# A change to a kernel

A Trainium2 kernel in raw Bass. Each change is traced through the code before it is run; then its result is given, and at the end why.

## The inputs

From the reference program:

~~~python
kernel_name = 'mk_vit_tower_d2_tok_img1024_r4_d8ce14'
~~~

The reference program's inputs, by name, type and shape:

~~~text
x: float32 [16, 3, 96, 96]
L0_tok_W_lin: float32 [256, 768]
L0_tok_b_lin: float32 [256]
L0_tok_class_token: float32 [1, 1, 256]
L0_tok_position_embeddings: float32 [1, 37, 256]
L0_attn_w_q: float32 [256, 1024]
L0_attn_w_k: float32 [256, 1024]
L0_attn_w_v: float32 [256, 1024]
L0_attn_w_o: float32 [1024, 256]
L0_attn_rel_bias_table: float32 [32, 16]
L0_ffn_router_w: float32 [7, 256]
L0_ffn_w_gate: float32 [7, 256, 1024]
L0_ffn_w_up: float32 [7, 256, 1024]
L0_ffn_w_down: float32 [7, 1024, 256]
L0_ffn_sw_gate: float32 [1, 256, 1024]
L0_ffn_sw_up: float32 [1, 256, 1024]
L0_ffn_sw_down: float32 [1, 1024, 256]
L1_attn_W_delta: float32 [256, 256]
L1_attn_b_delta: float32 [256]
L1_attn_W_value: float32 [256, 256]
L1_attn_b_value: float32 [256]
L1_ffn_W_r: float32 [256, 256]
L1_ffn_W_k: float32 [256, 256]
L1_ffn_W_v: float32 [256, 256]
L1_ffn_mu_r: float32 [256]
L1_ffn_mu_k: float32 [256]
~~~

## The kernel

This version passes the check below. Parts that the changes do not touch are left out, as marked.

~~~python
import math
from contextlib import ExitStack
import numpy as np
import concourse.bass as bass
from concourse import mybir
F32 = mybir.dt.float32
F32R = mybir.dt.float32r
ACT = mybir.ActivationFunctionType
ALU = mybir.AluOpType
AX = mybir.AxisListType
P = 128
B = 16
# ... lines 13 to 16 left out
N = B * T
D = 256
KD = D // P
FP = 3 * PATCH * PATCH
KF = FP // P
HEADS = 16
DH = 64
INNER = HEADS * DH
HP = INNER // P
HID = 1024
KH = HID // P
E = 7
NX = E + 1
C = 2
NC = N // C
BC = B // C
NPC = BC * NP
PAIRS = B // 2
# ... lines 35 to 40 stand in the diff
SLOTS = 256
ST = SLOTS // P
W1 = KD * HID
BUCKETS = 32
EPS = 1e-5
MC = [(0, 0), (1, 0), (0, 1), (1, 1)]
# ... lines 47 to 57 stand in the diff
YLAST = E * SLOTS
# ... lines 59 to 65 stand in the diff
            return ctx.enter_context(nc.sbuf_tensor(name, [P, cols], dt))
        def sem(name):
            return ctx.enter_context(nc.semaphore(name))
        ws = sb("w_stage", 3 * W1)
        vreg = sb("v_region", PAIRS * INNER)
        hT = sb("hT", KD * N)
        xnf = sb("xn_f32", KD * NT)
        xc = sb("x_centred", KD * N)
        sq = sb("x_squared", KD * N)
        rstd = sb("rstd", N)
        eps = sb("eps", 1)
# ... lines 77 to 80 left out
        bias = sb("bias_pair", HEADS * T2)
        stat = sb("softmax_stats", 3 * 3 * 8)
        pb = sb("params", PB)
        cb = sb("consts", CB)
        tb = sb("bias_table", HEADS)
        ones = sb("ones_over_d", P)
        zero = sb("zeros", P)
        small = sb("small", 24)
        wh = sb("w_hi", 3 * W1, F32R)
        wl = sb("w_lo", 3 * W1, F32R)
        cr = sb("c_region", 2 * HP * N, F32R)
        xh = sb("xn_hi", KD * NT, F32R)
        xl = sb("xn_lo", KD * NT, F32R)
        ps = ctx.enter_context(nc.psum_tensor("ps", [P, 8, 512], F32))
# ... lines 95 to 108 left out
        G = KD * SLOTS
        r0 = 2 * KH * SLOTS
        def xg(e):
            o = 2 * KH * SLOTS + (e % 2) * 2 * G
            return cr[:, o:o + G], cr[:, o + G:o + 2 * G]
# ... lines 114 to 121 stand in the diff
        rx = TT * D
        xt_f, x_rows = vreg[:, 0:rx], vreg[:, rx:rx + E * G]
        l1_s = vreg[:, rx:rx + L1W]
        cbc = vreg[:, 0:E * N]
# ... lines 126 to 135 stand in the diff
        def last_part(i):
            if i < 4:
                return wh[:, L1AT[i]:L1AT[i] + KD * D], wl[:, L1AT[i]:L1AT[i] + KD * D]
            x_h, x_l = xg(NX)
            return x_h[:, 0:KD * D], x_l[:, 0:KD * D]
        tmp = [vreg[:, o:o + KD * N] for o in [L1W + k * KD * N for k in range(4)] + [0, KD * N]]
# ... lines 142 to 148 stand in the diff
        XT = [(0, 4, 7, 0), (4, 8, 7, 0), (8, 10, 6, 0)]
        assert XT[-1][1] == TT * KD
        LG0, POS0, CNT0 = 0, 48, 96
        count_i = ctx.enter_context(nc.sbuf_tensor("count_i", [P, 1], mybir.dt.int32))
        row_i = ctx.enter_context(nc.sbuf_tensor("row_i", [P, 3 * TT], mybir.dt.uint32))
        s = {n: sem(n) for n in (
            "d_par d_const d_table d_l1 d_out "
            "const_set pad_set mask_set bias_mm bias_ev d_bias tok_hi tok_lo tok_mm cls_set h_ready "
# ... lines 157 to 163 stand in the diff
            "up_lo dn0_hi dn0_lo gu_mm silu_ok gate_mul "
            "weighted cbe_set hid_hi hid_lo dn_mm moe_mm l1_hi l1_lo ra_mm ra_sig "
            "mix_mul mix_ok mix_hi mix_lo mixr_lo rk_mm r_sig k_relu k_sq k_hi k_lo vv_mm gated out_ok out0_ok").split()}
        d_patch = [sem(f"d_patch{i}") for i in range(3)]
        d_w = [sem(f"d_w{i}") for i in range(3)]
        w_hi = [sem(f"w_hi{i}") for i in range(3)]
        w_lo = [sem(f"w_lo{i}") for i in range(3)]
        HALVES = ("g0", "u0", "g1", "u1")
        PARTS = HALVES + ("dn",)
        d_e = {n: sem(f"d_{n}") for n in PARTS}
        hi_e = {n: sem(f"hi_{n}") for n in PARTS}
        lo_e = {n: sem(f"lo_{n}") for n in PARTS}
# ... lines 176 to 178 left out
        def bank(k, cols=512, off=0):
            return ps[:, k, off:off + cols]
        def chunk(a, c, width=N):
            return pat(a, c * NC, [width, KD], [1, NC])
        def piece(a, n, rows=KH):
# ... lines 184 to 190 left out
        def v_bank(pair, n):
            return 2 * (pair % 2) + n if pair < PPC else 2 + n
# ... lines 193 to 201 stand in the diff
            for i in range(3):
                for o, x, n in ((wlin_s, w_lin, KF * D // 3), (patch_s, patches, PW // 3)):
                    sp.dma_start(o[:, i * n:(i + 1) * n], x[:, i * n:(i + 1) * n]).then_inc(d_patch[i], 16)
            sp.dma_start(pb[:], par).then_inc(s["d_par"], 16)
            sp.dma_start(cb[:], const).then_inc(s["d_const"], 16)
            sp.dma_start(tb[0:BUCKETS, :], table).then_inc(s["d_table"], 16)
            def part(p):
                return ws[:, p * W1:(p + 1) * W1]
# ... lines 210 to 217 stand in the diff
            sp.wait_ge(s["mask_set"], 1)
            for b2 in range(2):
                sp.dma_start(pat(bias[b2 * T:(b2 + 1) * T, :], b2 * T, [T2, HEADS], [1, T]),
                             bias_q[0:T, :].rearrange("p (h k) -> p h k", h=HEADS)).then_inc(s["d_bias"], 16)
            sp.dma_start(xrows[0:E * SLOTS, :].rearrange("(p r) n -> p (r n)", p=P).rearrange("p (a b) -> p a b", b=P),
                         pat(zero[:], 0, [0, E * SLOTS * D // P // P], [1, P])).then_inc(s["d_zero"], 16)
            sp.dma_start(yrows[YLAST - SLOTS:YLAST, :].rearrange("(p r) n -> p (r n)", p=P).rearrange("p (a b) -> p a b", b=P),
                         pat(zero[:], 0, [0, SLOTS * D // P // P], [1, P])).then_inc(s["d_zero"], 16)
            sp.dma_start(yrows[ZROW:ZROW + P, :].rearrange("p (a b) -> p a b", b=P),
                         pat(zero[:], 0, [0, D // P], [1, P])).then_inc(s["d_zero"], 16)
            def load(n, e, rows=KH):
                x = e % NX
                if n == "dn":
                    sp.dma_start(piece(ws, n, rows).rearrange("p (k n) -> p k n", k=rows),
                                 w_down[x].rearrange("(k p) n -> p k n", p=P)[:, 0:rows, :]).then_inc(d_e[n], 16)
                else:
                    w, j = (w_gate if n[0] == "g" else w_up), int(n[1])
                    sp.dma_start(piece(ws, n),
                                 w[x].rearrange("(k p) n -> p k n", p=P)[:, :, j * (HID // 2):(j + 1) * (HID // 2)]
                                 ).then_inc(d_e[n], 16)
            def reload(n, e, rows=KH):
# ... lines 239 to 244 stand in the diff
            load("u0", 0)
            load("g1", 0)
            load("u1", 0)
            sp.wait_ge(w_lo[2], 2)
# ... lines 249 to 252 left out
            sp.wait_ge(s["d_rows"], 16 * 2 * TT)
            sp.dma_start(x_rows[:, 0:G].rearrange("p (s n) -> p s n", s=ST),
                         xrows[0:SLOTS, :].rearrange("(s p) n -> p s n", p=P)).then_inc(s["d_x1"], 16)
            sp.dma_start(x_rows[:, G:E * G].rearrange("p (s n) -> p s n", n=D),
                         xrows[SLOTS:E * SLOTS, :].rearrange("(s p) n -> p s n", p=P)).then_inc(s["d_x2"], 16)
# ... lines 258 to 269 left out
            for c in range(C):
                if c == 0:
                    sp.wait_ge(s["out0_ok"], 1)
                else:
                    sp.wait_ge(s["out_ok"], KD)
                sp.dma_start(out.rearrange("(m p) n -> p m n", p=P)[:, :, c * NC:(c + 1) * NC],
                             chunk(tmp[5], c)).then_inc(s["d_out"], 16)
            sp.wait_ge(s["d_out"], 16 * C)
        @block.gpsimd
        def _(pool):
            g = nc.gpsimd
            g.memset(ones[:], 1.0 / D).then_inc(s["const_set"], 1)
            g.memset(zero[:], 0.0).then_inc(s["const_set"], 1)
            g.memset(eps[:], EPS).then_inc(s["const_set"], 1)
            for a in (xnf, xh, xl):
                g.memset(pat(a[:], N, [NT, KD], [1, NT - N]).bitcast(F32), 0.0).then_inc(s["pad_set"], 1)
            g.memset(bias[0:T2, :], MASK).then_inc(s["mask_set"], 1)
            def half_low(n, e):
                pool.wait_ge(hi_e[n], e + 1)
                g.tensor_tensor(piece(wl, n), piece(ws, n), piece(wh, n).bitcast(F32),
                                ALU.subtract).then_inc(lo_e[n], 1)
            def down_low(e, rows=KH):
# ... lines 292 to 300 stand in the diff
                    sc = pat(sreg[0:T2, :], (t % 3) * SC, [T2, 8], [1, T2])
                    g.tensor_tensor(sc, sc, pat(stat[0:T2, :], (t % 3) * 24, [1, 8], [0, T2]),
                                    ALU.subtract).then_inc(s["shifted"], 1)
                if t >= 1:
# ... lines 305 to 307 left out
                    g.tensor_tensor(sc, sc, pat(stat[0:T2, :], (u % 3) * 24 + 16, [1, 8], [0, T2]),
                                    ALU.mult).then_inc(s["normed"], 1)
                if 4 <= t < 8:
                    r = slice(2 * W1 + (t - 4) * W1 // 4, 2 * W1 + (t - 3) * W1 // 4)
                    pool.wait_ge(w_hi[2], 2)
                    w = g.tensor_tensor(wl[:, r], ws[:, r], wh[:, r].bitcast(F32), ALU.subtract)
# ... lines 314 to 324 stand in the diff
                    g.indirect_dma_start(xrows, bass.IndirectOffsetOnAxis(ap=row_i[0:n, k * TT + t:k * TT + t + 1], axis=0),
                                         xt_f[0:n, t * D:(t + 1) * D], None).then_inc(s["d_rows"], 16)
            half_low("u0", 1)
            half_low("u1", 1)
            down_low(1)
            pool.wait_ge(s["count_set"], 1)
# ... lines 331 to 389 left out
            for c in range(C):
                pool.wait_ge(s["mix_hi"], 2 * c + 2)
                g.tensor_tensor(chunk(xl[:], c), chunk(tmp[2], c), chunk(xh[:], c).bitcast(F32),
                                ALU.subtract).then_inc(s["mixr_lo"], 1)
            pool.wait_ge(s["gated"], 1)
            g.tensor_tensor(chunk(tmp[5], 0), chunk(hT[:], 0), chunk(tmp[2], 0), ALU.add).then_inc(s["out0_ok"], 1)
        @block.scalar
        def _(act):
# ... lines 398 to 401 left out
            def w_high(p, n):
                a.activation(wh[:, p * W1:p * W1 + n], ws[:, p * W1:p * W1 + n], ACT.Copy).then_inc(w_hi[p], 1)
            for i in range(3):
                act.wait_ge(d_patch[i], 32)
                for o, x, n in ((wh, wlin_s, KF * D // 3), (patch_h, patch_s, PW // 3)):
# ... lines 407 to 412 stand in the diff
                act.wait_ge(s["ln_xc"], 2 * L + c + 1)
                a.activation(chunk(sq[:], c), chunk(xc[:], c), ACT.Square).then_inc(s["ln_sq"], 1)
# ... lines 415 to 421 stand in the diff
                act.wait_ge(s["ln_xn"], 2 * L + c + 1)
                a.activation(chunk(xh[:], c, NT), chunk(xnf[:], c, NT), ACT.Copy).then_inc(s["ln_hi"], 1)
# ... lines 424 to 432 left out
            act.wait_ge(s["const_set"], 3)
            act.wait_ge(s["pad_set"], 3)
            norm(0)
            def v_evac(pair):
                act.wait_ge(s["v_mm"], 2 * pair + 1)
# ... lines 438 to 447 stand in the diff
                if hp >= 2:
                    act.wait_ge(s["sc_mm"], 2 * hp - 2)
# ... lines 450 to 461 left out
            for t in range(2 * HP + 2):
# ... lines 463 to 472 left out
                if t == 3:
                    act.wait_ge(d_w[2], 32)
# ... lines 475 to 482 left out
                if t >= 2:
                    act.wait_ge(s["ctx_mm"], v + 1)
# ... lines 485 to 491 stand in the diff
            def shared_down_high(i, done):
# ... lines 493 to 504 stand in the diff
            shared_down_high(0, s["dn0_hi"])
            def silu(e, u):
                done = 0 if isinstance(e, int) and e == 0 else e * 16 - BACK
                act.wait_ge(s["gu_mm"], done + (u + 1))
                if not (isinstance(e, int) and e == 0 and u < 2):
                    act.wait_ge(s["gate_mul"], done + (u - 1))
                a.activation(silu_b[:, (u % 2) * NC:(u % 2 + 1) * NC], bank(2 * (u % 2), NC),
                             ACT.Silu).then_inc(s["silu_ok"], 1)
            def shared_high(u):
                act.wait_ge(s["gate_mul"], u + 1)
# ... lines 515 to 518 left out
            def tokens_copy(i):
                n0, n1, b, o = XT[i]
                act.wait_ge(s["xt_mm"], i + 1)
                a.activation(xt_f[:, n0 * P:n1 * P], bank(b, (n1 - n0) * P, o), ACT.Copy).then_inc(s["xt_ok"], 1)
            for u in range(FRONT):
# ... lines 524 to 527 left out
                if u == 1:
                    log_exp_tables()
                    root(1, 1)
                    shared_high(1)
# ... lines 532 to 542 stand in the diff
                act.wait_ge(s["rt_shift"], 1)
                a.activation(ex, ex, ACT.Exp).then_inc(s["rt_exp"], 1)
# ... lines 545 to 661 left out
            for i, (m, c) in enumerate(MC):
                act.wait_ge(s["ra_mm"], 2 * i + 1)
                a.activation(tmp[0][:, m * N + c * NC:m * N + (c + 1) * NC], bank(4 + i, NC), ACT.Sigmoid,
                             bias=pb[:, PB_BD + m:PB_BD + m + 1]).then_inc(s["ra_sig"], 1)
# ... lines 666 to 701 left out
        def _(dve):
            v = nc.vector
            chain = [0]
            def link(ins):
                chain[0] += 1
                ins.then_inc(s["dve_chain"], 1)
                dve.wait_ge(s["dve_chain"], chain[0])
            def sub(o, x, hi):
                return v.tensor_tensor(o, x, hi.bitcast(F32), ALU.subtract)
            def w_low(p, n):
                return sub(wl[:, p * W1:p * W1 + n], ws[:, p * W1:p * W1 + n],
                           wh[:, p * W1:p * W1 + n]).then_inc(w_lo[p], 1)
# ... lines 714 to 718 left out
            dve.wait_ge(w_hi[2], 1)
            w_low(2, W1)
            dve.wait_ge(s["d_par"], 16)
            link(v.tensor_tensor(small[:, 0:KD], pb[:, PB_CLS:PB_CLS + KD],
# ... lines 723 to 728 stand in the diff
                                       in0=bank(4 + i, NPC).rearrange("p (b n) -> p b n", b=BC),
                                       scalar=pb[:, PB_BLIN + m:PB_BLIN + m + 1],
                                       in1=pat(pb[:], PB_POS + m * T + 1, [0, BC], [1, NP]),
# ... lines 732 to 738 stand in the diff
                v.tensor_tensor(chunk(xnf[:], c, NT), chunk(xc[:], c), pat(rstd[:], c * NC, [0, KD], [1, NC]),
                                ALU.mult).then_inc(s["ln_xn"], 1)
            def low(L, c):
                dve.wait_ge(s["ln_hi"], 2 * L + c + 1)
                sub(chunk(xl[:], c, NT), chunk(xnf[:], c, NT), chunk(xh[:], c, NT)).then_inc(s["ln_lo"], 1)
# ... lines 744 to 749 stand in the diff
                    if L == 0 and c == 0:
                        dve.wait_ge(s["bias_mm"], 1)
# ... lines 752 to 756 left out
            def v_evac(pair):
                dve.wait_ge(s["v_mm"], 2 * pair + 2)
# ... lines 759 to 768 stand in the diff
                    hp = t // 2
# ... lines 770 to 773 left out
                    v.tensor_tensor(pat(sc, 0, [PPC * T2, 2], [T2, PPC], [1, T2]),
                                    pat(ps[0:T2, 0, :], 0, [512, 2], [T2, PPC], [1, T2]),
                                    pat(bias[0:T2, :], 2 * hp * T2, [T2, 2], [0, PPC], [1, T2]),
                                    ALU.add).then_inc(s["sc_ev"], 1)
                    dve.wait_ge(s["sc_ev"], t + 1)
                    v.tensor_reduce(stat[0:T2, (t % 3) * 24:(t % 3) * 24 + 8], sc.rearrange("p (g k) -> p g k", g=8),
                                    AX.X, ALU.max).then_inc(s["maxed"], 1)
                if 1 <= t <= 2 * HP:
# ... lines 782 to 784 left out
                    v.tensor_reduce(sm, pat(sreg[0:T2, :], (u % 3) * SC, [T2, 8], [1, T2]),
                                    AX.X, ALU.add).then_inc(s["summed"], 1)
# ... lines 787 to 797 left out
            def piece_low(n, e):
                dve.wait_ge(hi_e[n], e + 1)
                sub(piece(wl, n), piece(ws, n), piece(wh, n)).then_inc(lo_e[n], 1)
            def add_attention(i):
                m, c = MC[i]
                r = slice(m * N + c * NC, m * N + (c + 1) * NC)
                dve.wait_ge(s["wo_mm"], i + 1)
                v.tensor_tensor(hT[:, r], hT[:, r], bank(6 - 2 * c + m, NC), ALU.add).then_inc(s["h_ready"], 1)
            def shared_down_low(i, ready, done):
                h = slice(2 * W1 + i * W1 // 2, 2 * W1 + (i + 1) * W1 // 2)
                dve.wait_ge(ready, 1)
                sub(wl[:, h], ws[:, h], wh[:, h]).then_inc(done, 1)
            add_attention(0)
            add_attention(1)
            piece_low("g0", 0)
            centre(1, 0)
            add_attention(2)
# ... lines 815 to 826 stand in the diff
            def shared_low(u):
                dve.wait_ge(s["hid_hi"], u + 1)
                if u >= 4:
# ... lines 830 to 850 stand in the diff
                                pat(mx5, 0, [1, TT], [0, E]), ALU.subtract).then_inc(s["rt_shift"], 1)
            def token_weights():
                dve.wait_ge(s["rt_exp"], 1)
                link(v.tensor_tensor(ex, ex, selm, ALU.mult))
                link(v.tensor_reduce(sm5, pat(ex, 0, [E, TT], [1, E]), AX.X, ALU.add))
                link(v.reciprocal(sm5, sm5))
# ... lines 857 to 879 stand in the diff
                for k in range(2):
                    w = v.scalar_tensor_tensor(out=pat(pick, k * 35, [E, TT], [1, E]), in0=pat(rank, 0, [E, TT], [1, E]),
                                               scalar=float(k), in1=pat(comb, 0, [8, TT], [1, E]),
                                               op0=ALU.is_equal, op1=ALU.mult)
                link(w)
                v.tensor_reduce(tok_w, pat(pick, 0, [E, 2 * TT], [1, E]), AX.X, ALU.add)
            def add_shared(i, done):
# ... lines 887 to 893 stand in the diff
                if u >= 2:
                    dve.wait_ge(s["hid_hi"], u - 1)
                    dve.wait_ge(s["hid_lo"], u - 1)
                v.tensor_tensor(prod_b[:, r], silu_b[:, r], bank(2 * (u % 2) + 1, NC),
                                ALU.mult).then_inc(s["gate_mul"], 1)
# ... lines 899 to 901 left out
                if u == 1:
                    shared_low(0)
                    normal(1, 1)
# ... lines 905 to 919 stand in the diff
                if u == 10:
                    dve.wait_ge(s["dn_mm"], KH)
                    add_shared(0, s["acc_ok"])
                    add_shared(1, s["acc_ok"])
            def rows_low(e):
# ... lines 925 to 927 left out
                sub(pat(x_l, 0, [SLOTS, KD], [1, SLOTS]), pat(src, 0, [SLOTS, KD], [1, SLOTS]) if e == 1 else src,
                    pat(x_h, 0, [SLOTS, KD], [1, SLOTS])).then_inc(s["g_xl"], 1)
            rows_low(1)
            piece_low("g1", 1)
            def back_mul(i):
# ... lines 933 to 937 left out
                v.tensor_tensor(prod_k[:, r], silu_k[:, r], bank(2 * (i % 2) + 1, NC), ALU.mult).then_inc(s["b_mul"], 1)
# ... lines 939 to 1117 left out
            for c in range(C):
                dve.wait_ge(s["k_relu"], c + 1)
                v.tensor_tensor(chunk(tmp[4], c), chunk(tmp[1], c), chunk(tmp[1], c), ALU.mult).then_inc(s["k_sq"], 1)
                dve.wait_ge(s["k_sq"], c + 1)
                dve.wait_ge(s["k_hi"], c + 1)
                sub(chunk(xk_l, c), chunk(tmp[4], c), chunk(xk_h, c)).then_inc(s["k_lo"], 1)
            dve.wait_ge(s["r_sig"], KD)
            dve.wait_ge(s["vv_mm"], KD)
            v.tensor_tensor(chunk(tmp[2], 0), chunk(tmp[0], 0), pat(bank(4), 0, [512, KD], [1, NC]),
                            ALU.mult).then_inc(s["gated"], 1)
            for m in range(KD):
# ... lines 1129 to 1133 left out
                v.tensor_tensor(tmp[5][:, r], hT[:, r], tmp[2][:, r], ALU.add).then_inc(s["out_ok"], 1)
        @block.tensor
        def _(pe):
            mm = nc.tensor.matmul
            def three(o, a_h, a_l, b_h, b_l, start, stop):
# ... lines 1139 to 1144 stand in the diff
                    w_ = slice(k * D + m * P, k * D + (m + 1) * P)
                    x_ = slice(k * NP * B + c * NPC, k * NP * B + (c + 1) * NPC)
                    w = three(bank(4 + i, NPC), wh[:, w_], wl[:, w_], patch_h[:, x_], patch_l[:, x_],
                              k == 0, k == KF - 1)
                    if k == KF - 1:
                        w.then_inc(s["tok_mm"], 1)
# ... lines 1151 to 1174 stand in the diff
            pe.wait_ge(s["d_table"], 16)
            for k in range(T):
                lhs = cb[0:BUCKETS, CB_OH + T - 1 - k:CB_OH + 2 * T - 1 - k]
# ... lines 1178 to 1181 left out
            def value(pair, n):
# ... lines 1183 to 1185 left out
                if pair not in (0, 1):
                    pe.wait_ge(s["v_ev_act"] if n == 0 else s["v_ev_dve"], pair - held + 1)
# ... lines 1188 to 1192 left out
            pe.wait_ge(s["ln_lo"], 1)
# ... lines 1194 to 1196 left out
            pe.wait_ge(s["ln_lo"], 2)
            def project(hp, c, j):
# ... lines 1199 to 1201 left out
                for k in range(KD):
                    w_ = slice(j * W1 + k * INNER + hp * P, j * W1 + k * INNER + (hp + 1) * P)
                    x_ = slice(k * NT + c * NC, k * NT + (c + 1) * NC)
                    w = three(bank(qk_bank(n) + j, NC), wh[:, w_], wl[:, w_], xh[:, x_], xl[:, x_], k == 0, k == KD - 1)
# ... lines 1206 to 1212 stand in the diff
            def output(m, c, k0, k1):
                for k in range(k0, k1):
# ... lines 1215 to 1222 left out
            for t in range(2 * HP + 2):
                if t < 2 * HP:
# ... lines 1225 to 1229 left out
                    for g in range(8):
                        pair, hd = PPC * half + g // 2, g % 2
# ... lines 1232 to 1263 left out
                if t >= 2:
# ... lines 1265 to 1268 left out
                    for g in range(8):
                        pair, hd = PPC * half + g % 4, g // 4
# ... lines 1271 to 1285 left out
            def gate_up(e, u):
                shared = isinstance(e, int) and e == 0
                c, j = unit(u) if shared else (u // KH, u % KH)
                if not (shared and u < 2):
                    pe.wait_ge(s["gate_mul"], u - 1 if shared else e * 16 + (u - 1 - BACK))
# ... lines 1291 to 1297 left out
            def down(e, u, first=False):
# ... lines 1299 to 1302 left out
                for m in range(KD):
                    w_ = slice(2 * W1 + j * D + m * P, 2 * W1 + j * D + (m + 1) * P)
# ... lines 1305 to 1313 stand in the diff
                w.then_inc(s["rt_mm"], 1)
            def turn_tokens(i):
                n0, n1, b, o = XT[i]
                if i == 1:
                    pe.wait_ge(s["xt_ok"], 1)
                if i == 2:
                    pe.wait_ge(s["count_set"], 1)
                for n in range(n0, n1):
                    t, k = n // KD, n % KD
# ... lines 1323 to 1335 stand in the diff
                    pe.wait_ge(s["d_x1"], 16)
                    pe.wait_ge(s["gate_mul"], FRONT - 1)
                else:
                    pe.wait_ge(s["d_x2"], 16)
                for k in range(KD):
                    for st in range(ST):
                        o = bank(0, P, k * SLOTS + st * P) if e == 1 else bank(4 + k, P, SLOTS + st * P)
                        w = nc.tensor.transpose(o, x_rows[:, (e - 1) * G + st * D + k * P:(e - 1) * G + st * D + (k + 1) * P],
                                                ident)
                w.then_inc(s["xg_mm"], 1)
# ... lines 1346 to 1355 stand in the diff
                if u == KH // 2:
                    half_ready(1, 0)
                if u == KH:
                    pe.wait_ge(s["ln_lo"], 4)
# ... lines 1360 to 1362 left out
                if u == 6:
                    pe.wait_ge(lo_e["dn"], 1)
# ... lines 1365 to 1379 stand in the diff
                for i in range(BACK + 2):
                    if i < BACK:
# ... lines 1382 to 1390 left out
                    if i >= 2:
                        j = i - 2
                        if j == 0:
                            pe.wait_ge(lo_e["dn"], NX + 1)
# ... lines 1395 to 1538 left out
def bucket_onehot():
    rp = 36 - np.arange(100)
    half, exact = BUCKETS // 2, BUCKETS // 4
    a = np.abs(rp)
    far = exact + (np.log(np.maximum(a, 1).astype(np.float32) / np.float32(exact))
                   / np.float32(math.log(128 / exact)) * np.float32(half - exact)).astype(np.int32)
    bucket = (rp > 0) * half + np.where(a < exact, a, np.minimum(far, half - 1))
    oh = np.zeros((P, 100), np.float32)
    for j in range(73):
        oh[bucket[j], j] = 1.0
    return oh
def routing_constants():
    p, f = np.arange(P), np.float32
    return np.concatenate([
        (p[:, None] < p[None, :]).astype(f),
        np.ones((P, P), f),
        (p[:, None] + P * np.arange(TT)[None, :] < N).astype(f),
        np.tile(SLOTS * np.arange(E), (P, TT)).astype(f)], axis=1)
def kernel(**inputs):
# ... lines 1558 to 1568 left out
    tri = np.tile((np.arange(E)[None, :] < np.arange(E)[:, None]).astype(np.float32).reshape(1, -1), (P, 1))
    last = [tiles(x[n].T) for n in ("L1_attn_W_delta", "L1_attn_W_value", "L1_ffn_W_r", "L1_ffn_W_k", "L1_ffn_W_v")]
    arrays = {
# ... lines 1572 to 1585 stand in the diff
    for name, a in arrays.items():
        a = np.ascontiguousarray(a)
# ... lines 1588 to 1593 left out
~~~

## The check

Each version is built for the chip and then run in the instruction-level simulator with its race detector on. The run must end, and the outputs must be finite and agree with the reference within bounds. A version can fail by a data race, a semaphore race, a deadlock, NaN or inf, wrong values, a read of memory that it has not written, or a refusal by the build. The simulator fills memory that was never written with NaN and refuses most reads of bytes that still belong to an earlier tile. The race detector takes semaphore waits and drains, with what follows from them, as order. Queue order serves between TensorE's matmuls and transposes, except in the row-tile case below; on another engine it does not order a compute instruction's write after an earlier compute instruction's read, whatever the distance. It also counts as data races, when nothing orders them, two engines on one PSUM bank and 32-partition quadrant, reads included; two matmuls from different row tiles of one tiling mode into one bank and quadrant; and two Pool instructions in which different Q7 cores both read or both write the same 16 partitions, the cores being counted from each operand's start partition. A wait on an engine's compute instruction covers its earlier compute instructions. Most reads of SBUF or PSUM bytes last written under another tensor's name are refused, padding included.

## Change 1, to the kernel above

~~~diff
--- before.py
+++ after.py
@@ -35,6 +35,7 @@
 PPC = PAIRS // C
 NT = 640
 TT = NT // P
+TA = NC // P
 T2 = 2 * T
 SC = 2 * PPC * T2
 MASK = -1e30
@@ -47,11 +48,12 @@
 PB_POS, PB_CLS, PB_BLIN, PB_BD, PB_BV, PB_MUR, PB_MUK, PB_WR = 0, 74, 76, 78, 80, 82, 84, 86
 PB = PB_WR + KD * E
 CB_ID, CB_TRI, CB_OH = 0, P, P + E * E
-CB = CB_OH + 100
+CB_R = CB_OH + 100
 RB_TRI, RB_ONES = 0, P
 RB_REAL = RB_ONES + P
 RB_BASE = RB_REAL + TT
 RB = RB_BASE + TT * E
+CB = CB_R + RB
 FRONT = 12
 BACK = KH * C - FRONT
 XROWS = E * SLOTS + N
@@ -59,7 +61,7 @@
 ZROW = YLAST + SLOTS
 def pat(a, off, *dims):
     return bass.AP(a.tensor, a.offset + off, [list(a.ap[0])] + [list(d) for d in dims])
-def vit_tower(nc, patches, w_lin, par, const, table, w_q, w_k, w_v, w_o, w_gate, w_up, w_down, w_l1, rconst, out):
+def vit_tower(nc, patches, w_lin, par, const, table, w_q, w_k, w_v, w_o, w_gate, w_up, w_down, w_l1, out):
     ctx = ExitStack()
     with ctx:
         def sb(name, cols, dt=F32):
@@ -114,8 +116,7 @@
         r0 += 4 * G
         bh_h, bh_l = cr[:, r0:r0 + BACK * NC], cr[:, r0 + BACK * NC:r0 + 2 * BACK * NC]
         r0 += 2 * BACK * NC
-        tri_r, one_r, sel_r = cr[:, r0:r0 + P], cr[:, r0 + P:r0 + 2 * P], cr[:, r0 + 2 * P:r0 + 2 * P + 8 * TT]
-        assert r0 + 2 * P + 8 * TT <= 2 * HP * N
+        assert r0 <= 2 * HP * N
         silu_g, prod_g = sreg[:, 0:2 * G], sreg[:, 2 * G:4 * G]
         L1W = 5 * KD * D
         XW = B * (T + 1)
@@ -126,10 +127,9 @@
         y_s = vreg[:, rx + E * G:rx + (E + 2) * G]
         back0, back1 = xt_f, vreg[:, rx + (E + 2) * G:rx + (E + 2) * G + TT * D]
         back2 = vreg[:, rx + (E - 2) * G:rx + (E - 2) * G + TT * D]
-        rc0 = L1W + 4 * KD * N
-        assert rx + (E + 2) * G + TT * D <= rc0 and E * N <= rx + E * G
-        rcb = vreg[:, rc0:rc0 + RB]
-        r1 = rc0 + RB
+        r1 = L1W + 4 * KD * N
+        assert rx + (E + 2) * G + TT * D <= r1 and E * N <= rx + E * G
+        rcb = cb[:, CB_R:CB]
         comb, count = vreg[:, r1:r1 + 40], vreg[:, r1 + 40:r1 + 41]
         row_f, tok_w = vreg[:, r1 + 41:r1 + 56], vreg[:, r1 + 56:r1 + 66]
         L1AT = (HID // 2, HID + HID // 2, W1 + HID // 2, W1 + HID + HID // 2)
@@ -142,7 +142,7 @@
         silu_k, prod_k = ptb[:, 2 * NC:4 * NC], sreg[:, 4 * G:4 * G + 2 * NC]
         silu_b, prod_b, wprod_b = (sreg[:, k * 2 * NC:(k + 1) * 2 * NC] for k in range(3))
         route = sreg[:, 4 * G + 2 * NC:3072]
-        ex = route[:, 0:35]
+        ex, sel = route[:, 0:35], route[:, 265:305]
         bias_q = ptb[:, 0:HEADS * T]
         cbe = ptb[:, 0:N]
         ident = cb[:, CB_ID:CB_ID + P]
@@ -157,7 +157,7 @@
             "ln_mean ln_xc ln_sq ln_var ln_log ln_rs ln_xn ln_hi ln_lo "
             "v_mm v_ev_act v_ev_dve q_mm k_mm q_ev k_ev sc_mm sc_ev maxed shifted expd summed recip normed "
             "pt_mm pt_ev ctx_mm ctx_hi ctx_lo wo_mm "
-            "d_rc d_zero d_rows d_x1 d_x2 xt_mm xt_ok sel_set pos_mm count_set rows_set acc_ok acc1_ok "
+            "d_zero d_rows d_x1 d_x2 xt_mm xt_ok sel_set pos_mm count_set rows_set acc_ok acc1_ok "
             "g_mm g_silu g_mul g_hi g_lo xg_mm g_xh g_xl g_y y_ok r_scaled mixed z_ok t_mm "
             "b_mm b_silu b_mul b_hi b_lo b_dn "
             "rt_mm rt_shift rt_exp dve_chain comb_set cb_mm cb_ev "
@@ -193,9 +193,11 @@
         def qk_bank(n):
             return 4 if n == 1 else 6
         def var_bank(L, c):
-            return 6 + c if L == 1 else 4 + 2 * c
+            if L == 1:
+                return bank(6, NC, P * c)
+            return bank(4 + 2 * c, NC)
         def mean_bank(L, c):
-            return 7 if L == 1 and c == 1 else 2 * c
+            return bank(6, NC, P) if L == 1 and c == 1 else bank(2 * c, NC)
         block = ctx.enter_context(nc.Block())
         @block.sync
         def _(sp):
@@ -210,8 +212,8 @@
             def rows(w, k):
                 return w.rearrange("(k p) n -> p k n", p=P)
             sp.dma_start(part(2).rearrange("p (k n) -> p k n", k=KD), rows(w_v, KD)).then_inc(d_w[2], 16)
+            sp.dma_start(part(1).rearrange("p (k n) -> p k n", k=KD), rows(w_k, KD)).then_inc(d_w[1], 16)
             sp.dma_start(part(0).rearrange("p (k n) -> p k n", k=KD), rows(w_q, KD)).then_inc(d_w[0], 16)
-            sp.dma_start(part(1).rearrange("p (k n) -> p k n", k=KD), rows(w_k, KD)).then_inc(d_w[1], 16)
             sp.wait_ge(w_lo[2], 1)
             sp.dma_start(part(2).rearrange("p (k n) -> p k n", k=HP), rows(w_o, HP)).then_inc(d_w[2], 16)
             sp.wait_ge(s["bias_ev"], 2)
@@ -239,6 +241,7 @@
                 sp.wait_ge(lo_e[n], e)
                 load(n, e, rows)
             sp.wait_ge(w_lo[0], 1)
+            sp.wait_ge(s["up_lo"], 2)
             load("g0", 0)
             sp.wait_ge(w_lo[1], 1)
             sp.wait_ge(s["up_lo"], 1)
@@ -292,9 +295,10 @@
                 pool.wait_ge(hi_e["dn"], e + 1)
                 g.tensor_tensor(piece(wl, "dn", rows), piece(ws, "dn", rows), piece(wh, "dn", rows).bitcast(F32),
                                 ALU.subtract).then_inc(lo_e["dn"], 1)
-            r = slice(W1 + W1 // 2, 2 * W1)
-            pool.wait_ge(w_hi[1], 1)
-            g.tensor_tensor(wl[:, r], ws[:, r], wh[:, r].bitcast(F32), ALU.subtract).then_inc(s["up_lo"], 1)
+            for p in (1, 0):
+                r = slice(p * W1 + W1 // 2, (p + 1) * W1)
+                pool.wait_ge(w_hi[p], 1)
+                g.tensor_tensor(wl[:, r], ws[:, r], wh[:, r].bitcast(F32), ALU.subtract).then_inc(s["up_lo"], 1)
             for t in range(2 * HP + 1):
                 if t < 2 * HP:
                     pool.wait_ge(s["maxed"], t + 1)
@@ -314,11 +318,16 @@
                     if t == 7:
                         w.then_inc(w_lo[2], 1)
             half_low("u0", 0)
-            pool.wait_ge(s["ln_lo"], 3)
-            half_low("u1", 0)
+            pool.wait_ge(hi_e["u1"], 1)
+            for k in range(KD):
+                if k == 1:
+                    pool.wait_ge(s["gate_mul"], 1)
+                r = slice(W1 + k * HID + HID // 2, W1 + (k + 1) * HID)
+                w = g.tensor_tensor(wl[:, r], ws[:, r], wh[:, r].bitcast(F32), ALU.subtract)
+            w.then_inc(lo_e["u1"], 1)
             pool.wait_ge(s["d_zero"], 48)
-            pool.wait_ge(s["rows_set"], 1)
             for t in range(TT):
+                pool.wait_ge(s["rows_set"], 1 if t < TA else 2)
                 pool.wait_ge(s["xt_ok"], (1, 1, 2, 2, 3)[t])
                 n = tokens(t)
                 for k in range(2):
@@ -407,6 +416,11 @@
                     a.activation(o[:, i * n:(i + 1) * n], x[:, i * n:(i + 1) * n], ACT.Copy).then_inc(s["tok_hi"], 1)
             act.wait_ge(d_w[2], 16)
             w_high(2, W1)
+            act.wait_ge(d_w[1], 16)
+            w_high(1, W1)
+            act.wait_ge(d_w[0], 16)
+            act.wait_ge(s["tok_mm"], 4)
+            w_high(0, W1)
             def preload(func, j):
                 a.activation(small[:, 8 + j:9 + j], eps[:, 0:1], func)
             def square(L, c):
@@ -415,7 +429,7 @@
             def root(L, c):
                 r = rstd[:, c * NC:(c + 1) * NC]
                 act.wait_ge(s["ln_var"], 2 * L + c + 1)
-                a.activation(r, bank(var_bank(L, c), NC), ACT.Ln, bias=eps[:, 0:1]).then_inc(s["ln_log"], 1)
+                a.activation(r, var_bank(L, c), ACT.Ln, bias=eps[:, 0:1]).then_inc(s["ln_log"], 1)
                 act.wait_ge(s["ln_log"], 2 * L + c + 1)
                 a.activation(r, r, ACT.Exp, scale=-0.5).then_inc(s["ln_rs"], 1)
             def high(L, c):
@@ -438,10 +452,6 @@
                 a.activation(v_half(pair, 0), ps[0:T2, v_bank(pair, 0), :], ACT.Copy).then_inc(s["v_ev_act"], 1)
             for pair in range(PPC):
                 v_evac(pair)
-                if pair < 2:
-                    act.wait_ge(d_w[pair], 16)
-                    act.wait_ge(s["tok_mm"], 4)
-                    w_high(pair, W1)
             def q_evac(n):
                 hp, c = n // 2, n % 2
                 act.wait_ge(s["q_mm"], n + 1)
@@ -485,7 +495,6 @@
                     hp, c = v // 2, v % 2
                     a.activation(ctx_h[:, hp * N + c * NC:hp * N + (c + 1) * NC], bank(4 + v % 2, NC),
                                  ACT.Copy).then_inc(s["ctx_hi"], 1)
-            act.dma_start(rcb, rconst).then_inc(s["d_rc"], 16)
             def piece_high(n, e, rows=KH):
                 act.wait_ge(d_e[n], e * 16 + 16)
                 a.activation(piece(wh, n, rows), piece(ws, n, rows), ACT.Copy).then_inc(hi_e[n], 1)
@@ -493,12 +502,10 @@
                 h = slice(2 * W1 + i * W1 // 2, 2 * W1 + (i + 1) * W1 // 2)
                 act.wait_ge(d_e["dn"], 16)
                 a.activation(wh[:, h], ws[:, h], ACT.Copy).then_inc(done, 1)
-            piece_high("g0", 0)
-            piece_high("u0", 0)
+            for n in ("g0", "u0", "u1", "g1"):
+                piece_high(n, 0)
             square(1, 0)
-            piece_high("g1", 0)
             root(1, 0)
-            piece_high("u1", 0)
             high(1, 0)
             preload(ACT.Silu, 7)
             act.wait_ge(s["wo_mm"], 4)
@@ -532,11 +539,12 @@
                     preload(ACT.Silu, 7)
                 if u == 2:
                     high(1, 1)
+                    tokens_copy(0)
                     shared_down_high(1, hi_e["dn"])
                 if u >= 2:
                     shared_high(u)
-                if u in (4, 5, 7):
-                    tokens_copy((4, 5, 7).index(u))
+                if u in (4, 6):
+                    tokens_copy(u // 2 - 1)
                 if u in (7, 8):
                     piece_high(("g0", "u0")[u - 7], 1)
             def weight_exponentials():
@@ -723,6 +731,8 @@
                                  pat(pb[:], PB_POS, [T, KD]), ALU.add))
             v.tensor_copy(pat(hT[:], 0, [N, KD], [T, B]),
                           pat(small[:], 0, [1, KD], [0, B])).then_inc(s["cls_set"], 1)
+            dve.wait_ge(w_hi[1], 1)
+            w_low(1, W1 // 2)
             for i, (m, c) in enumerate(MC):
                 dve.wait_ge(s["tok_mm"], i + 1)
                 v.scalar_tensor_tensor(out=pat(hT[:], m * N + c * NC + 1, [T, BC], [1, NP]),
@@ -732,7 +742,7 @@
                                        op0=ALU.add, op1=ALU.add).then_inc(s["h_ready"], 1)
             def centre(L, c):
                 dve.wait_ge(s["ln_mean"], 2 * L + c + 1)
-                v.tensor_tensor(chunk(xc[:], c), chunk(hT[:], c), pat(bank(mean_bank(L, c)), 0, [0, KD], [1, NC]),
+                v.tensor_tensor(chunk(xc[:], c), chunk(hT[:], c), pat(mean_bank(L, c), 0, [0, KD], [1, NC]),
                                 ALU.subtract).then_inc(s["ln_xc"], 1)
             def normal(L, c):
                 dve.wait_ge(s["ln_rs"], 2 * L + c + 1)
@@ -744,6 +754,9 @@
             def norm(L):
                 centre(L, 0)
                 centre(L, 1)
+                if L == 0:
+                    dve.wait_ge(w_hi[0], 1)
+                    w_low(0, W1 // 2)
                 for c in range(C):
                     normal(L, c)
                     low(L, c)
@@ -759,10 +772,9 @@
                 v.tensor_copy(v_half(pair, 1), ps[0:T2, v_bank(pair, 1), :]).then_inc(s["v_ev_dve"], 1)
             for pair in range(PPC):
                 v_evac(pair)
-                if 1 <= pair < 3:
-                    p = pair - 1
-                    dve.wait_ge(w_hi[p], 1)
-                    w_low(p, W1 // (p + 1))
+            dve.wait_ge(s["d_const"], 16)
+            v.memset(sel, 0.0).then_inc(s["sel_set"], 1)
+            dve.wait_ge(s["sel_set"], 1)
             dve.wait_ge(s["d_bias"], 32)
             for t in range(2 * HP + 3):
                 if t < 2 * HP:
@@ -815,12 +827,6 @@
             piece_low("g1", 0)
             normal(1, 0)
             low(1, 0)
-            add_attention(3)
-            dve.wait_ge(s["d_rc"], 16)
-            v.tensor_copy(tri_r, rcb[:, RB_TRI:RB_TRI + P])
-            v.tensor_copy(one_r, rcb[:, RB_ONES:RB_ONES + P])
-            v.memset(sel_r.bitcast(F32), 0.0).then_inc(s["sel_set"], 1)
-            dve.wait_ge(s["sel_set"], 1)
             gt, eq = sreg[:, 1800:2045], sreg[:, 2045:2290]
             rank, selm, mx5, sm5 = route[:, 40:75], route[:, 75:110], route[:, 110:115], route[:, 115:120]
             rowb, pick, lg = route[:, 120:155], route[:, 155:225], route[:, 225:265]
@@ -830,21 +836,23 @@
                     dve.wait_ge(s["dn_mm"], u - 3)
                 r = slice((u % 4) * NC, (u % 4 + 1) * NC)
                 sub(hid_l[:, r], prod_b[:, (u % 2) * NC:(u % 2 + 1) * NC], hid_h[:, r]).then_inc(s["hid_lo"], 1)
-            jj = ([8, TT], [0, E], [1, E])
-            ee = ([8, TT], [1, E], [0, E])
-            three = ([49, TT], [E, E], [1, E])
-            def rank_experts():
-                dve.wait_ge(s["rt_mm"], 1)
-                link(v.tensor_copy(lg, bank(6, 40, LG0)))
-                link(v.tensor_tensor(pat(gt, 0, *three), pat(lg, 0, *jj), pat(lg, 0, *ee), ALU.is_gt))
-                link(v.tensor_tensor(pat(eq, 0, *three), pat(lg, 0, *jj), pat(lg, 0, *ee), ALU.is_equal))
+            def take_logits(i, t0, t1):
+                dve.wait_ge(s["rt_mm"], i)
+                link(v.tensor_copy(lg[:, t0 * 8:t1 * 8], bank(6, (t1 - t0) * 8, LG0 + t0 * 8)))
+            def rank_experts(t0, t1):
+                n = t1 - t0
+                jj, ee = ([8, n], [0, E], [1, E]), ([8, n], [1, E], [0, E])
+                three = ([49, n], [E, E], [1, E])
+                r = slice(t0 * E, t1 * E)
+                link(v.tensor_tensor(pat(gt, 0, *three), pat(lg, t0 * 8, *jj), pat(lg, t0 * 8, *ee), ALU.is_gt))
+                link(v.tensor_tensor(pat(eq, 0, *three), pat(lg, t0 * 8, *jj), pat(lg, t0 * 8, *ee), ALU.is_equal))
                 link(v.tensor_tensor(pat(eq, 0, *three), pat(eq, 0, *three),
-                                     pat(cb[:], CB_TRI, [0, TT], [E, E], [1, E]), ALU.mult))
-                link(v.tensor_tensor(gt, gt, eq, ALU.add))
-                link(v.tensor_reduce(rank, pat(gt, 0, [E, TT * E], [1, E]), AX.X, ALU.add))
-                link(v.tensor_scalar(selm, rank, 1.5, None, ALU.is_lt))
-                v.tensor_tensor(pat(sel_r, 0, [8, TT], [1, E]), pat(selm, 0, [E, TT], [1, E]),
-                                pat(rcb, RB_REAL, [1, TT], [0, E]), ALU.mult).then_inc(s["sel_set"], 1)
+                                     pat(cb[:], CB_TRI, [0, n], [E, E], [1, E]), ALU.mult))
+                link(v.tensor_tensor(gt[:, 0:n * 49], gt[:, 0:n * 49], eq[:, 0:n * 49], ALU.add))
+                link(v.tensor_reduce(rank[:, r], pat(gt, 0, [E, n * E], [1, E]), AX.X, ALU.add))
+                link(v.tensor_scalar(selm[:, r], rank[:, r], 1.5, None, ALU.is_lt))
+                v.tensor_tensor(pat(sel, t0 * 8, [8, n], [1, E]), pat(selm, t0 * E, [E, n], [1, E]),
+                                pat(rcb, RB_REAL + t0, [1, n], [0, E]), ALU.mult).then_inc(s["sel_set"], 1)
             def shift_logits():
                 link(v.tensor_reduce(mx5, pat(lg, 0, [8, TT], [1, E]), AX.X, ALU.max))
                 v.tensor_tensor(pat(ex, 0, [E, TT], [1, E]), pat(lg, 0, [8, TT], [1, E]),
@@ -857,23 +865,30 @@
                 v.memset(pat(comb, E, [8, TT]), 1.0).then_inc(s["comb_set"], 1)
                 v.tensor_tensor(pat(comb, 0, [8, TT], [1, E]), pat(ex, 0, [E, TT], [1, E]),
                                 pat(sm5, 0, [1, TT], [0, E]), ALU.mult).then_inc(s["comb_set"], 1)
-            def rows():
-                dve.wait_ge(s["pos_mm"], 1)
-                v.tensor_reduce(count, bank(6, E, CNT0), AX.X, ALU.max)
-                link(v.tensor_tensor(pat(rowb, 0, [E, TT], [1, E]), pat(bank(6), POS0, [8, TT], [1, E]),
-                                     pat(rcb, RB_BASE, [E, TT], [1, E]), ALU.add))
+            def rows(i, t0, t1):
+                n = t1 - t0
+                r = slice(t0 * E, t1 * E)
+                dve.wait_ge(s["pos_mm"], i)
+                if t1 == TT:
+                    v.tensor_reduce(count, bank(6, E, CNT0), AX.X, ALU.max)
+                link(v.tensor_tensor(pat(rowb, t0 * E, [E, n], [1, E]), pat(bank(6), POS0 + t0 * 8, [8, n], [1, E]),
+                                     pat(rcb, RB_BASE, [0, n], [1, E]), ALU.add))
                 for k in range(2):
-                    w = v.scalar_tensor_tensor(out=pick[:, k * 35:k * 35 + 35], in0=rank, scalar=float(k), in1=rowb,
-                                               op0=ALU.is_equal, op1=ALU.mult)
+                    w = v.scalar_tensor_tensor(out=pick[:, k * 35 + t0 * E:k * 35 + t1 * E], in0=rank[:, r],
+                                               scalar=float(k), in1=rowb[:, r], op0=ALU.is_equal, op1=ALU.mult)
                 link(w)
-                v.tensor_scalar(pat(rowb, E - 1, [E, TT]), pat(rowb, E - 1, [E, TT]),
-                                float(SLOTS - ZROW), None, ALU.add)
-                link(v.tensor_reduce(row_f[:, 0:2 * TT], pat(pick, 0, [E, 2 * TT], [1, E]), AX.X, ALU.add))
-                v.tensor_copy(row_i[:, 0:2 * TT], row_f[:, 0:2 * TT]).then_inc(s["rows_set"], 1)
-                v.tensor_copy(count_i[:], count).then_inc(s["count_set"], 1)
+                for k in range(2):
+                    w = v.tensor_reduce(row_f[:, k * TT + t0:k * TT + t1],
+                                        pat(pick, k * 35 + t0 * E, [E, n], [1, E]), AX.X, ALU.add)
+                link(w)
+                v.tensor_copy(pat(row_i[:], t0, [TT, 2], [1, n]),
+                              pat(row_f, t0, [TT, 2], [1, n])).then_inc(s["rows_set"], 1)
+                if t1 == TT:
+                    v.tensor_copy(count_i[:], count).then_inc(s["count_set"], 1)
             def late_rows():
                 o = row_f[:, 2 * TT:3 * TT]
-                link(v.tensor_tensor(o, pat(rowb, E - 1, [E, TT]), pat(selm, E - 1, [E, TT]), ALU.mult))
+                link(v.tensor_scalar(o, pat(rowb, E - 1, [E, TT]), float(SLOTS - ZROW), None, ALU.add))
+                link(v.tensor_tensor(o, o, pat(selm, E - 1, [E, TT]), ALU.mult))
                 link(v.tensor_scalar(o, o, float(ZROW), None, ALU.add))
                 v.tensor_copy(row_i[:, 2 * TT:3 * TT], o)
             def choice_weights():
@@ -887,7 +902,9 @@
                 m, c = MC[i]
                 r = slice(m * N + c * NC, m * N + (c + 1) * NC)
                 v.tensor_tensor(hT[:, r], hT[:, r], bank(4 + i, NC), ALU.add).then_inc(done, 1)
-            dve.wait_ge(s["d_const"], 16)
+            take_logits(1, 0, TA)
+            add_attention(3)
+            rank_experts(0, TA)
             for u in range(FRONT):
                 r = slice((u % 2) * NC, (u % 2 + 1) * NC)
                 dve.wait_ge(s["silu_ok"], u + 1)
@@ -905,15 +922,18 @@
                     shared_low(1)
                 if u == 2:
                     low(1, 1)
+                if u == 3:
+                    take_logits(2, TA, TT)
+                    rank_experts(TA, TT)
                 if u >= 2:
                     shared_low(u)
                 if u == 2:
-                    rank_experts()
+                    rows(1, 0, TA)
+                if u == 4:
+                    shared_down_low(1, hi_e["dn"], lo_e["dn"])
+                    rows(2, TA, TT)
+                if u == 5:
                     shift_logits()
-                if u == 3:
-                    shared_down_low(1, hi_e["dn"], lo_e["dn"])
-                if u == 4:
-                    rows()
                     late_rows()
                 if u == 8:
                     piece_low("g0", 1)
@@ -1139,6 +1159,11 @@
                 mm(o, a_h, b_h, start=start, stop=False)
                 mm(o, a_h, b_l, start=False, stop=False)
                 return mm(o, a_l, b_h, start=False, stop=stop)
+            def keep_clock(n):
+                for _ in range(n):
+                    mm(bank(3, P), zero[:], zero[:], start=True, stop=True)
+            pe.wait_ge(s["const_set"], 3)
+            keep_clock(15)
             for k in range(KF):
                 pe.wait_ge(s["tok_lo"], 2 * (k // 2) + 2)
                 for i, (m, c) in enumerate(MC):
@@ -1151,24 +1176,20 @@
             def mean(L, c):
                 pe.wait_ge(s["h_ready"], 4 * L + 2 * c + 2)
                 for k in range(KD):
-                    w = mm(bank(mean_bank(L, c), NC), ones[:], hT[:, k * N + c * NC:k * N + (c + 1) * NC],
+                    w = mm(mean_bank(L, c), ones[:], hT[:, k * N + c * NC:k * N + (c + 1) * NC],
                            start=(k == 0), stop=(k == KD - 1))
                 w.then_inc(s["ln_mean"], 1)
             def variance(L, c):
                 pe.wait_ge(s["ln_sq"], 2 * L + c + 1)
                 for k in range(KD):
-                    w = mm(bank(var_bank(L, c), NC), ones[:], sq[:, k * N + c * NC:k * N + (c + 1) * NC],
+                    w = mm(var_bank(L, c), ones[:], sq[:, k * N + c * NC:k * N + (c + 1) * NC],
                            start=(k == 0), stop=(k == KD - 1))
                 w.then_inc(s["ln_var"], 1)
-            def keep_clock(n):
-                for _ in range(n):
-                    mm(bank(3, P), zero[:], ident, start=True, stop=True)
             def norm(L):
                 mean(L, 0)
                 mean(L, 1)
                 variance(L, 0)
                 variance(L, 1)
-            pe.wait_ge(s["const_set"], 3)
             pe.wait_ge(s["cls_set"], 1)
             norm(0)
             pe.wait_ge(s["d_const"], 16)
@@ -1206,7 +1227,7 @@
                 w.then_inc(s["q_mm"] if j == 0 else s["k_mm"], 1)
             pe.wait_ge(w_lo[0], 1)
             pe.wait_ge(w_lo[1], 1)
-            pe.wait_ge(s["up_lo"], 1)
+            pe.wait_ge(s["up_lo"], 2)
             for c in range(C):
                 for j in range(2):
                     project(0, c, j)
@@ -1305,9 +1326,9 @@
                     w = three(bank(4 + 2 * c + m, NC), wh[:, w_], wl[:, w_], hid_h[:, x_], hid_l[:, x_],
                               first, shared and u == KH - 1)
                 w.then_inc(s["dn_mm"], 1)
-            def logits():
-                pe.wait_ge(s["ln_xn"], 4)
-                for t in range(TT):
+            def logits(t0, t1, normed):
+                pe.wait_ge(s["ln_xn"], normed)
+                for t in range(t0, t1):
                     for k in range(KD):
                         w = mm(bank(6, E, LG0 + t * 8), xnf[:, k * NT + t * P:k * NT + (t + 1) * P],
                                pb[:, PB_WR + k * E:PB_WR + (k + 1) * E], start=(k == 0), stop=(k == KD - 1))
@@ -1323,13 +1344,13 @@
                     w = nc.tensor.transpose(bank(b, P, o + (n - n0) * P),
                                             xnf[:, k * NT + t * P:k * NT + (t + 1) * P], ident)
                 w.then_inc(s["xt_mm"], 1)
-            def positions():
-                pe.wait_ge(s["sel_set"], 2)
-                for t in range(TT + 1):
+            def positions(t0, t1, chosen):
+                pe.wait_ge(s["sel_set"], chosen)
+                for t in range(t0, t1):
                     o = bank(6, 8, POS0 + t * 8) if t < TT else bank(6, 8, CNT0)
                     for j in range(min(t + 1, TT)):
-                        w = mm(o, tri_r if j == t else one_r, sel_r[:, j * 8:(j + 1) * 8],
-                               start=(j == 0), stop=(j == min(t, TT - 1)))
+                        w = mm(o, rcb[:, RB_TRI:RB_TRI + P] if j == t else rcb[:, RB_ONES:RB_ONES + P],
+                               sel[:, j * 8:(j + 1) * 8], start=(j == 0), stop=(j == min(t, TT - 1)))
                 w.then_inc(s["pos_mm"], 1)
             def turn_rows(e):
                 if e == 1:
@@ -1346,10 +1367,12 @@
             def half_ready(j, e):
                 pe.wait_ge(lo_e[f"g{j}"], e + 1)
                 pe.wait_ge(lo_e[f"u{j}"], e + 1)
+            logits(0, TA, 3)
             half_ready(0, 0)
             pe.wait_ge(s["ln_lo"], 3)
             gate_up(0, 0)
             mean(1, 1)
+            turn_tokens(0)
             gate_up(0, 1)
             variance(1, 1)
             for u in range(2, FRONT):
@@ -1365,15 +1388,18 @@
                 if u == KH + 2:
                     pe.wait_ge(s["xt_ok"], 3)
                     pe.wait_ge(s["count_set"], 1)
-                if u == 5:
-                    positions()
                 if u == FRONT - 1:
                     turn_rows(1)
                 down(0, u - 2, first=u - 2 in (0, KH))
+                if u == 2:
+                    pe.wait_ge(s["ln_log"], 4)
+                    positions(0, TA, 2)
                 if u == 3:
-                    logits()
-                if u in (4, 5, 7):
-                    turn_tokens((4, 5, 7).index(u))
+                    logits(TA, TT, 4)
+                if u == 4:
+                    positions(TA, TT + 1, 3)
+                if u in (4, 6):
+                    turn_tokens(u // 2 - 1)
             down(0, FRONT - 2)
             down(0, FRONT - 1)
             def back():
@@ -1572,14 +1598,13 @@
         "patches": tiles(im),
         "w_lin": tiles(x["L0_tok_W_lin"].T),
         "par": np.concatenate(per, axis=1),
-        "const": np.concatenate([np.eye(P, dtype=np.float32), tri, bucket_onehot()], axis=1),
+        "const": np.concatenate([np.eye(P, dtype=np.float32), tri, bucket_onehot(), routing_constants()], axis=1),
         "table": x["L0_attn_rel_bias_table"],
         "w_q": x["L0_attn_w_q"], "w_k": x["L0_attn_w_k"], "w_v": x["L0_attn_w_v"], "w_o": x["L0_attn_w_o"],
         "w_gate": np.concatenate([x["L0_ffn_sw_gate"], x["L0_ffn_w_gate"]]),
         "w_up": np.concatenate([x["L0_ffn_sw_up"], x["L0_ffn_w_up"]]),
         "w_down": np.concatenate([x["L0_ffn_sw_down"], x["L0_ffn_w_down"]]),
         "w_l1": np.concatenate(last, axis=1),
-        "rconst": routing_constants(),
     }
     nc = bacc.Bacc("TRN2", target_bir_lowering=False, num_devices=1)
     feed, args = {}, []
~~~

### Trace

1. Hunks in order.
- Constants: `TA = NC // P`; `cb` grows by `RB` and holds the routing constants; `rconst`, `d_rc`, `tri_r`, `one_r`, `sel_r` go; `sel = route[:, 265:305]` is new; `r1` moves down by `RB`.
- `var_bank`, `mean_bank` return views: for L=1, var c=0 is bank 6 at 0, var c=1 and mean c=1 are bank 6 at 128.
- SP: `w_k` loads before `w_q`; `up_lo >= 2` before `load("g0", 0)`.
- Pool: upper low halves of parts 1 and 0 (`up_lo` twice); `u1` low split in two; `rows_set` 1 or 2 per tile.
- ACT: `w_high(1)`, `w_high(0)` early; four `piece_high` together; `tokens_copy` at u = 2, 4, 6.
- DVE: `w_low(1)`, `w_low(0)` early; `sel` memset before attention; `take_logits`, `rank_experts`, `rows` split by tile range; `add_attention(3)` moved; `late_rows` adds the offset itself.
- PE: `keep_clock(15)` first; `logits`, `positions` split; `turn_tokens` at the front and u = 4, 6; `up_lo >= 2`.
- Host: constants concatenated.

2. Sizes. `oh` covers 73 = 2T−1 offsets and `PB_CLS = 74 = KD*T`, so T = 37, N = 592, NC = 296, TA = 2, TT = 5, T2 = 74, PPC = 4, SC = 592. RB = 256+5+35 = 296 columns, 1184 bytes more in `cb`; the total cannot be formed, since lines 77 to 80 are left out. Bank 6 at 128 ends at 424, inside 512. `sel` starts at 4G+2NC+265 = 2048+592+265 = 2905 of `sreg`, past the three score slots (3×592 = 1776) and the 2290 end of `eq`, and ends at 2945, under 3072.

3. Early weights. Does `w_high(1, W1)` overwrite `wh` still read by the token matmuls? They read `wh` columns below KF×D; `tok_lo >= 2*(k//2)+2` over three parts gives KF = 6, so 1536 < W1 = 2048. Part 1 is clear; part 0 waits `tok_mm >= 4`. `w_low(0)` and the Pool half follow `w_hi[0]`, which carries that wait. Where `wlin_s` and `patch_s` lie is left out. For deadlock: DVE `w_low(0)` needs only `w_hi[0]`, which needs `tok_mm`, not DVE's norm. `up_lo` has one producer; SP and PE wait for 2, both increments.

4. `keep_clock(15)` reads `zero` after `const_set >= 3` and writes bank 3 with `start=True`; the first token matmuls use banks 4 to 7. Both operands are fp32 SBUF.

5. `sel`. The memset is waited by `sel_set >= 1`; `rank_experts(0,2)` gives 2, `rank_experts(2,5)` gives 3, matching `positions(..., 2)` and `(..., 3)`. Column 7 of each group holds the memset zero. `d_const >= 16` precedes all DVE reads of `rcb`. `sel` and `rcb` are both fp32, a legal matmul pair.

6. Bank 6, first half. PE order: `logits(0,2,3)`, `gate_up(0,0)`, `mean(1,1)`, `turn_tokens(0)`, `gate_up(0,1)`, `variance(1,1)`.
- `logits` writes columns 0..14 after `ln_xn >= 3`; `normal(1,0)` waited `ln_rs >= 3`, so ACT's read of var c=0 in bank 6 is over. `add_attention(0)` read bank 6 earlier on DVE and is covered by `ln_xn`.
- `mean(1,1)` writes bank 6 after `h_ready >= 8`, raised by `add_attention(3)`, which now follows the linked `take_logits(1,0,2)`. That orders the DVE read before the PE write.
- `variance(1,1)` overwrites the mean after `ln_sq >= 4`, which follows `ln_xc >= 4`, the centre's read. The placement of `centre(1,1)` is left out (lines 899 to 901).
- `positions(0,2,2)` at u=2 waits `ln_log >= 4`, after ACT's Ln read.
- `turn_tokens(0)` writes bank 7; `add_attention(1)` read it before `ln_xn` 3.

7. What does `take_logits` read? `bank(6, (t1 - t0) * 8, LG0 + t0 * 8)`: columns 0..15, then 16..39. `logits` writes E = 7 of each 8. Columns 7 and 15 hold the variance c=0 values (0..295 written) under the same name `ps`; 23, 31, 39 likewise. They are finite and `jj`, `ee` read only 7 per group.

8. Bank 6, second half. PE at u=2 issues `positions(0,2,2)` (columns 48..63, `pos_mm` = 1). At u=3 it issues `gate_up(0,3)`, `down(0,1)`, then `logits(2,5,4)`, writing bank 6 columns 16..38 on all 128 partitions. DVE at u=2 runs: gate multiply (`gate_mul` = 3), `low(1,1)` (`ln_lo` = 4), `shared_low(2)` (`hid_lo` = 3), then `rows(1, 0, TA)`, which after `pos_mm >= 1` reads `pat(bank(6), POS0 + t0 * 8, ...)`. Is that read ordered against the `logits` write?
- `logits` waits `ln_xn >= 4`, raised by `normal(1,1)` at DVE u=1, before `rows`.
- `gate_up(0,3)` waits `gate_mul >= 2`, DVE u=1.
- `down(0,1)`: its waits are left out (lines 1299 to 1302); `shared_low(1)` and `shared_low(2)` both precede `rows` in DVE order, so the hidden-tile counts for u−2 = 1 cannot cover it.
- `pe.wait_ge(s["ln_log"], 4)` concerns ACT only.
- `rows_set` is waited only by Pool in the printed lines; `count_set` is raised only when `t1 == TT`.
- In the other direction, DVE first waits `rt_mm >= 2` at u=3, after `rows(1,...)`; `pos_mm >= 1` covers only matmuls before `logits`.
The Trainium skill, "PSUM — Partial Sum Buffer", states that two engines on one bank and quadrant collide even at disjoint columns. The PE write to 16..38 and the DVE read of 48..62 share bank 6 with no order either way: a data race.

9. Later bank 6 uses. `positions(2,6,3)` at u=4 waits `sel_set >= 3`, after `take_logits(2)` and `rows(1)`. `turn_tokens(2)` at u=6 waits `count_set >= 1`, raised at the end of `rows(2)`. `tokens_copy(2)` follows `xt_mm >= 3`. These hold. `start=True` in `logits` clears bits only; finished position data stays.

10. Token copies. `tokens_copy(0)` at ACT u=2 needs `xt_mm` 1, raised before `variance(1,1)`. `turn_tokens(1)` waits `xt_ok >= 1` before reusing bank 7. PE u=4 and ACT u=4 pair up without a cycle: ACT's copy needs PE u=4, which needs `gate_mul >= 3` and `sel_set >= 3`, both independent of that copy.

11. Routing values. `RB_BASE` with step 0 repeats `SLOTS*arange(E)`, equal for each tile. `row_i` pattern `[TT,2],[1,n]` writes columns 0,1,5,6, then 2..4 and 7..9; Pool tile t<2 waits `rows_set` 1, the rest 2. `pick` rewritten in `rows(2)` uses columns 14..34 and 49..69, disjoint from the first call. `late_rows` computes (rowb + SLOTS − ZROW)·selm + ZROW as before, each step linked. `gt`, `eq` reuse is ordered by the links.

12. Pool `u1` split writes `wl` columns 2560..3071 and 3584..4095, the same piece; `hi_e["u1"]` guards it. ACT's `piece_high("u1")` before `square(1,0)` needs only the DMA. Which waits order these overwrites after the projection matmuls is left out.

13. Weighing. No cycle and no illegal operand was found. The fault of step 8 rests on missing order in printed lines, so the detector should meet it on any schedule: `logits(TA, TT, 4)` writes bank 6 while `rows(1, 0, TA)` reads it. Only an unprinted wait, such as one in `gate_up` or `down`, could close it, and a counter at those indices is raised too early. The forecast is a PSUM bank race.

Verdict before the run: it fails with a data race (chance of passing: 7 in 100).

### Result

The version failed with a data race.

~~~text
PsumBankConflict: PSUM bank conflict (core 0): DVE READ(ps) and the earlier PE WRITE(ps) both use PSUM bank 6, partitions 0-31, and nothing orders them: the earlier instruction is PE instruction #985 and engine DVE is only synchronized with PE instructions through #961.
Prior Instruction I-3858 :  PE Matmult out=[dt.float32@ps_set+3104:[[4096, 128], [1, 7]]] in=[dt.float32@params_set+93:[[100, 128], [1, 7]], dt.float32@xn_f32_set+1152:[[1280, 128], [1, 128]]] start_tensor_calc=False stop_tensor_calc=True tile_size=(128, 128) tile_position=(0, 0)  update:S[rt_mm]++1
Current Instruction I-1942 : DVE TensorTensor wait:S[pos_mm]>=1 out=[dt.float32@s_region_set+2760:[[3072, 128], [1, 14]]] in=[dt.float32@ps_set+3120:[[4096, 128], [8, 2], [1, 7]], dt.float32@consts_set+538:[[573, 128], [0, 2], [1, 7]]] op=AluOpType.add  update:S[dve_chain]++1
~~~

## Trying a fix

Step 8 found this: PE instruction #985 is `logits(TA, TT, 4)` writing bank 6, and the DVE read waiting `pos_mm` >= 1 is `rows(1, 0, TA)`. The repair must hold that write until `rows_set` reaches 1, raised after the read; other printed bank 6 reuses already wait.

~~~diff
--- before.py
+++ after.py
@@ -1396,4 +1396,5 @@
                     positions(0, TA, 2)
                 if u == 3:
+                    pe.wait_ge(s["rows_set"], 1)
                     logits(TA, TT, 4)
                 if u == 4:
~~~

`rows(1, 0, TA)` needs only `positions(0, TA, 2)`, which PE issues at u=2, so the wait forms no cycle, and DVE asks for `rt_mm` 2 only afterwards. The second `rows_set` increment follows the first on DVE, so the count of 1 does not race. The remaining risk is a second fault that this one hid, in the early `piece_high("u1", 0)`, the early `tokens_copy(0)` or the moved row arithmetic, whose neighbours are partly left out. A pass is more likely than not. Chance of passing: 83 in 100.

The patched version passed the check.

The run confirms that the wait closes the race and shows no second fault; the patched version was not run on a chip. It cures the fault, giving up the overlap of `logits(TA, TT, 4)` with `rows(1, 0, TA)`, whose steps after the bank read need no such order. The forecast's "needs only `positions(0, TA, 2)`" is false: on DVE `shared_low(2)` comes first, with `dve.wait_ge(s["hid_hi"], u + 1)`. No cycle follows from it: the patched run ended.

## Why change 1 failed

By the Trainium skill, "PSUM — Partial Sum Buffer", two engines need order on one bank and quadrant, whatever the columns. Before the change PE issued `logits()` at u=3 and `positions()` at u=5, so DVE's `pos_mm` wait covered both. The split put a `logits` call behind the `positions` call that the reader waits for. By that page, an overlap on a chip raises `PSUM_COLLISION` and can return wrong positions (not run).

The trace in hindsight. The forecast was right. Step 8 decided it and named the pair that the message reports, with the right columns.

Step 8 rested in part on the left-out lines of `gate_up` and `down`; the message settles that none of them orders the pair. Steps 2 (space total), 3 (`wlin_s`, `patch_s`), 6 (`centre(1,1)`) and 12 (overwrites after the projections) touched left-out lines. The patched version passed the check, which clears the doubts of steps 3, 6 and 12 for the simulator only.

To carry over. When a PSUM stage is split into tile ranges and interleaved, list each PE, DVE and ACT access to the shared bank and quadrant, reads included. Check that every pair from two different engines is ordered, by a wait or by what follows from one, whatever the columns, since the increment that the reader waits for, which once followed the write in the PE queue, may now precede it.
